# Adaptive-norm gated scan, gated feed-forward and top-2 mixture of experts

A Trainium2 kernel in raw Bass, and a series of changes to it. Each change is traced through the code, then its result is given.

The first `nc.Block` passes eight blocks of 512 tokens through a software pipeline: every engine runs `step` for r from 0 to 10, with r 4 to 7 inside a `Fori` loop of two trips, and `q.near(-d)` picks the block that each stage works on. The tensor engine multiplies and transposes into PSUM, the scalar engine evaluates activations, the vector engine normalizes, gates and routes, and gpsimd adds the remaining terms and scatters each token's row twice into the DRAM tensor `routed`. Buffers such as `rows` and `slot_i` hold two blocks, chosen by `q.par`, and explicit semaphore counts built from `q.v` and `q.half` order the pipeline's accesses. `scattered[0]` and `scattered[1]` each receive 16 from one padding store and then 128 for each block of their parity. The second `nc.Block` reads tiles of 128 rows from `routed`, applies the experts and adds the gated results.

## The inputs

The reference program's inputs, by name, type and shape:

~~~text
L0_attn_x: float32 [2, 2048, 256]
L0_attn_rms_mix_w: float32 [256]
L0_attn_rms_ffn_w: float32 [256]
L0_attn_Wg: float32 [256, 256]
L0_attn_bg: float32 [256]
L0_attn_Wv: float32 [256, 256]
L0_attn_bv: float32 [256]
L0_attn_Wd: float32 [256, 256]
L0_attn_bd: float32 [256]
L0_attn_W_gate: float32 [768, 256]
L0_attn_W_up: float32 [768, 256]
L0_attn_W_out: float32 [256, 768]
L0_ffn_router_w: float32 [256, 8]
L0_ffn_w1: float32 [8, 256, 704]
L0_ffn_v1: float32 [8, 256, 704]
L0_ffn_w2: float32 [8, 704, 256]
L0_ffn_bias: float32 [256]
L0_c: float32 [2, 256]
L0_wmod: float32 [256, 1536]
~~~

## The kernel

This version passes the check below. Parts that the changes do not touch are left out, as marked.

~~~python
from contextlib import ExitStack
import numpy as np
import concourse.bass as bass
from concourse import mybir
P = 128
B, S, D = 2, 2048, 256
T = B * S
KD = D // P
BLK = 512
TPB = BLK // P
NBLK = T // BLK
FA = 768
KFA = FA // P
E, F, TOPK = 8, 704, 2
KF = -(-F // P)
F_LAST = F - (KF - 1) * P
FH = F // 2
ROW = D + E + 1
REGION = T + P
ROWS = E * REGION + P
MOE_TILES = (TOPK * T + E * (P - 1)) // P
PAD_TILE = MOE_TILES
EXPW = KD * 2 * F + KF * D
EPS_LN, EPS_RMS = 1e-5, 1e-6
ALU = mybir.AluOpType
ACT = mybir.ActivationFunctionType
AX = mybir.AxisListType
F32, F32R = mybir.dt.float32, mybir.dt.float32r
BF16, I32, U32 = mybir.dt.bfloat16, mybir.dt.int32, mybir.dt.uint32
C_ID, C_TRI, C_IOTA, C_OFF, C_TOK, C_PAD = 0, P, 2 * P, 2 * P + TPB * E, 2 * P + TPB * E + E, 2 * P + TPB * E + E + B * TPB
C_TILE = C_PAD + 1
C_N = C_TILE + 1
V_BIAS, V_MIX, V_FFN, V_N = 0, 3 * KD, 4 * KD, 5 * KD
M_S1, M_A1, M_S2, M_A2, M_GBB, M_N = 0, 1, 2, 3, 4, 5
def constants():
# ... lines 36 to 39 left out
    c[:, C_IOTA:C_IOTA + TPB * E] = np.tile(np.arange(E), TPB)
# ... lines 41 to 47 left out
class Block512:
    def __init__(self, n, turn=None):
        self.n, self.turn = n, turn
        self.par = n % 2
        self.v = n if turn is None else turn * 2 + n
        self.half = n // 2 if turn is None else turn + n // 2
    def near(self, d):
        return Block512(self.n + d, self.turn)
def ring_plan(banks):
    order = []
    for r in range(NBLK + 2):
        if r >= 2:
            order += [("gu", r - 2, k) for k in range(2 * KFA)] + [("out", r - 2, k) for k in range(2)]
        if r < NBLK:
            order += [("gvd", r, k) for k in range(3 * KD)]
    return {u: (n % banks, order[n - banks] if n >= banks else None) for n, u in enumerate(order)}
def adaln_moe_kernel(nc, x, gvd_t, gu_t, out_t, vecs, cond_t, wmod, bias, router, w13, w2, consts, out):
    RING = 5
# ... lines 66 to 69 left out
    def at(name, shape, dt, offset=None):
        size = int(np.prod(shape[1:])) * (2 if dt == BF16 else 4)
        if offset is None:
            offset = place[0]
            place[0] = (offset + size + 31) // 32 * 32
        return nc.alloc_sbuf_tensor_at(name, shape, dt, offset=offset)
    with ctx:
        def sem(name):
            return ctx.enter_context(nc.semaphore(name))
        RES = 1
# ... lines 80 to 86 left out
        counts_i = at("counts_i", [P, E], I32)
        pad_rows = at("pad_rows", [P, ROW], F32)
        g_mark = at("g_mark", [P, 2], F32)
        place[0] = base + E * EXPW * 4
        x_moe = at("x_moe", [P, 2, ROW], F32)
        xT_moe = at("xT_moe", [P, 2, KD, P], F32)
# ... lines 93 to 97 left out
        tok_moe = at("tok_moe", [P, 2, 1], I32)
        assert place[0] <= top_at
        place[0] = base
        gvd_raw = at("gvd_raw", [P, KD, 3 * D], F32)
        assert place[0] <= base + RES * EXPW * 4
        place[0] = base + RES * EXPW * 4
        gvd_hi, gvd_lo = (at(f"gvd_{s}", [P, KD, 3 * D], F32R) for s in ("hi", "lo"))
        gu_hi, gu_lo = (at(f"gu_{s}", [P, KD, 2 * FA], F32R) for s in ("hi", "lo"))
        out_hi, out_lo = (at(f"out_{s}", [P, KFA, D], F32R) for s in ("hi", "lo"))
        hid_at = place[0]
        hid_hi, hid_lo = (at(f"hid_{s}", [P, KFA, BLK], F32R) for s in ("hi", "lo"))
        gu_raw = at("gu_raw", [P, KD, 2 * FA], F32, hid_at)
        wmod_sb = at("wmod_sb", [P, KD, 6 * D], F32, hid_at + KD * 2 * FA * 4)
        assert hid_at + 2 * KD * 2 * FA * 4 <= place[0]
        xnT_hi, xnT_lo = (at(f"xnT_{s}", [P, KD, BLK], F32R) for s in ("hi", "lo"))
        xn2T_hi, xn2T_lo = (at(f"xn2T_{s}", [P, KD, BLK], F32R) for s in ("hi", "lo"))
        mod = at("mod", [P, B, M_N, D], F32)
        x_sb = at("x_sb", [P, TPB, D], F32)
        x_again = at("x_again", [P, TPB, D], F32)
        h_sb = at("h_sb", [P, 2, TPB, D], F32)
        xa_sb = at("xa_sb", [P, 2, TPB, D], F32)
        g_raw = at("g_raw", [P, B * 2 * D], F32, place[0])
        xo_sb = at("xo_sb", [P, TPB, D], F32)
        xn_sb = at("xn_sb", [P, TPB, D], F32)
        sg_sb = at("sg_sb", [P, KD, BLK], F32)
        tv_sb = at("tv_sb", [P, KD, BLK], F32)
        dec_sb = at("dec_sb", [P, KD, BLK], F32)
        sig_sb = at("sig_sb", [P, 2, BLK], F32)
        gg_sb = at("gg_sb", [P, 2, BLK], F32)
        hf_sb = at("hf_sb", [P, 2, BLK], F32)
        rows = at("rows", [P, 2, TPB, ROW], F32)
        ct_rep = at("ct_rep", [P, KD * B, P], F32, place[0])
        hT_sb = at("hT_sb", [P, KD, BLK], F32)
        squares = at("squares", [P, TPB, D], F32)
        squares2 = at("squares2", [P, TPB, D], F32)
        vec = at("vec", [P, V_N], F32)
        rw_sb = at("rw_sb", [P, KD, E], F32)
        bias_row = at("bias_row", [P, D], F32)
        ct = at("ct", [P, KD, B], F32)
        ct_sig = at("ct_sig", [P, KD, B], F32)
        carry = at("carry", [P, B, KD], F32)
        tri = at("tri", [P, P], BF16)
        ones = at("ones", [P, P], BF16)
        ones_f = at("ones_f", [P, E], F32)
        minus_half = at("minus_half", [P, TPB], F32)
        stats = at("stats", [P, TPB, 6], F32)
        mv = at("mv", [P, TPB, 2], F32)
        ve = at("ve", [P, TPB], F32)
        rstd = at("rstd", [P, TPB], F32)
        ssq = at("ssq", [P, TPB], F32)
        ms = at("ms", [P, TPB], F32)
        rms = at("rms", [P, TPB], F32)
        ssq2 = at("ssq2", [P, TPB], F32)
        ms2 = at("ms2", [P, TPB], F32)
        rms2 = at("rms2", [P, TPB], F32)
# ... lines 153 to 158 left out
        ee = at("ee", [P, TPB, E], F32)
        pp = at("pp", [P, TPB, E], F32)
        top = at("top", [P, TPB, E], F32)
        top_i = at("top_i", [P, TPB, E], U32)
        top_f = at("top_f", [P, TPB, 2], F32)
        hot = at("hot", [P, 2, TPB, E], F32)
# ... lines 165 to 172 left out
        slot_i = at("slot_i", [P, 2, 2, TPB], I32)
        tok_f = at("tok_f", [P, B, TPB], F32)
        counts = at("counts", [P, E], F32)
        tiles_i = at("tiles_i", [P, E], I32)
        tiles_f = at("tiles_f", [P, E], F32)
        tiles_end = at("tiles_end", [P, E], F32)
        step_e = at("step_e", [P, E], F32)
        passed = at("passed", [P, E], F32)
        jump = at("jump", [P, E], F32)
        turn_mark = at("turn_mark", [P, 1], F32)
        tcol = at("tcol", [P, 2], F32)
        tcol2 = at("tcol2", [P, 3], F32)
        assert place[0] <= top_at, place[0] - top_at
        out_raw = h_sb
        ident = cn[:, C_ID:C_ID + P]
        ps = ctx.enter_context(nc.psum_tensor("ps", [P, 8, BLK], F32))
        tp = [ps[:, RING, :], ps[:, RING + 1, :]]
        rt = ps[:, RING + 2, :]
        logits = rt[:, 0:TPB * E].rearrange("p (i e) -> p i e", e=E)
        ranks = rt[:, 64:64 + TPB * E].rearrange("p (i e) -> p i e", e=E)
        total = rt[:, 128:128 + E]
        routed = nc.dram_tensor("routed", [ROWS, ROW], F32, kind="Internal").ap()
        xf = x.rearrange("b s d -> (b s) d")
        consts_in, mod_in, raw_in = sem("consts_in"), sem("mod_in"), [sem(f"raw_in{n}") for n in range(3)]
        small_ready = sem("small_ready")
        cond_sig, cond_act, cond_rep = sem("cond_sig"), sem("cond_act"), sem("cond_rep")
        mod_mm, mod_rows = sem("mod_mm"), sem("mod_rows")
# ... lines 200 to 202 left out
        bn, aggr, var_eps, rstd_r = sem("bn"), sem("aggr"), sem("var_eps"), sem("rstd_r")
        xh, h_scaled, h_ready = sem("xh"), sem("h_scaled"), sem("h_ready")
        ssq_r, ms_r, rms_r, xn_r = sem("ssq_r"), sem("ms_r"), sem("rms_r"), sem("xn_r")
        xnT_t, xnT_h, xnT_l = sem("xnT_t"), sem("xnT_h"), sem("xnT_l")
        gvd_mm, gvd_act = sem("gvd_mm"), sem("gvd_act")
        xs_r, dec_r, scanned, carried = sem("xs_r"), sem("dec_r"), sem("scanned"), sem("carried")
        sT_t, xa_r = sem("sT_t"), sem("xa_r")
        ssq2_r, ms2_r, rms2_r, xn2_r = sem("ssq2_r"), sem("ms2_r"), sem("rms2_r"), sem("xn2_r")
        xn2T_t, xn2T_h, xn2T_l = sem("xn2T_t"), sem("xn2T_h"), sem("xn2T_l")
        gu_mm = sem("gu_mm")
# ... lines 213 to 224 left out
        TABS = 10
# ... lines 226 to 228 left out
        def bank(kind, q, k):
            return ps[:, ring[kind, q.n, k][0], :]
# ... lines 231 to 240 left out
        def load_expert(eng, e):
# ... lines 242 to 247 left out
            eng.dma_start(experts[0:F_LAST, o + (KF - 1) * D:o + KF * D],
                          w2[e, (KF - 1) * P:F, :]).then_inc(experts_in, 16)
        def mark(g):
            g.tensor_tensor(g_mark[:, 0:1], cn[:, 0:1], cn[:, 0:1], ALU.add)
        def f32(ap):
            return ap.bitcast(F32)
        def body(step, stages):
            for r in range(4):
                step(r, None)
            with stages.Fori(0, 2, 1) as turn:
                step(4, turn)
                step(5, turn)
            for r in range(8, NBLK + 3):
                step(r, None)
        with nc.Block() as block:
            @block.sync
            def _(sp):
                def load_x(q):
                    if q.n >= 1:
                        sp.wait_ge(xh, q.v)
                    sp.dma_start(x_sb[:], xf[bass.ds(q.half * BLK + q.par * S, BLK), :]
                                 .rearrange("(i p) d -> p i d", p=P)).then_inc(x_in, 16)
                def load_x_again(q):
                    if q.n >= 1:
                        sp.wait_ge(base_out, q.v * 16)
                    sp.dma_start(x_again[:], xf[bass.ds(q.half * BLK + q.par * S, BLK), :]
                                 .rearrange("(i p) d -> p i d", p=P)).then_inc(x_again_in, 16)
                def store_base(q):
                    sp.wait_ge(base_r, q.v + 1)
                    sp.dma_start(out[bass.ds(q.half * BLK + q.par * S, BLK), :]
                                 .rearrange("(i p) d -> p i d", p=P), x_again[:]).then_inc(base_out, 16)
# ... lines 279 to 292 left out
                for e in range(RES):
                    load_expert(sp, e)
                def step(r, turn):
                    q = Block512(r, turn)
                    if r >= 3:
                        load_x_again(q.near(-3))
                    if r + 1 < NBLK:
                        load_x(q.near(1))
                    if r >= 3:
                        store_base(q.near(-3))
# ... lines 303 to 305 left out
            def _(pe):
                def three(dst, a_hi, a_lo, b_hi, b_lo, first, last):
                    pe.matmul(dst, a_hi, b_hi, start=first, stop=False)
                    pe.matmul(dst, a_lo, b_hi, start=False, stop=False)
                    return pe.matmul(dst, a_hi, b_lo, start=False, stop=last)
# ... lines 311 to 318 left out
                def xn_transposes(q):
                    pe.wait_ge(xn_r, q.v + 1)
                    for c in range(KD):
                        if q.n >= 1:
                            pe.wait_ge(xa_r, q.v * 2 - 1 + c)
                        for i in range(TPB):
                            mm = pe.transpose(tp[c][:, i * P:(i + 1) * P], xn_sb[:, i, c * P:(c + 1) * P], ident)
                        mm.then_inc(xnT_t, 1)
# ... lines 327 to 350 left out
                def xn2_transposes(q):
                    pe.wait_ge(xn2_r, q.v + 1)
                    for c in range(KD):
                        if q.n + 1 < NBLK:
                            pe.wait_ge(xnT_l, (q.v + 1) * KD + c + 1)
                        for i in range(TPB):
                            mm = pe.transpose(tp[c][:, i * P:(i + 1) * P], xn_sb[:, i, c * P:(c + 1) * P], ident)
                        mm.then_inc(xn2T_t, 1)
# ... lines 359 to 379 left out
                def h2_transposes(q):
                    pe.wait_ge(h2_ready, q.v + 1)
                    for c in range(KD):
                        pe.wait_ge(xn2T_l, (q.v + 1) * KD + c + 1 if q.n + 1 < NBLK else NBLK * KD)
                        for i in range(TPB):
                            mm = pe.transpose(tp[c][:, i * P:(i + 1) * P], rows[:, q.par, i, c * P:(c + 1) * P], ident)
                        mm.then_inc(hT_t, 1)
# ... lines 387 to 395 left out
                def rank_tokens(q):
                    pe.wait_ge(chosen_r, q.v + 1)
                    for i in range(TPB):
                        pe.matmul(ranks[:, i, :], tri[:], chosen_b[:, i, :], start=True, stop=False)
                        for j in range(i):
                            pe.matmul(ranks[:, i, :], ones[:], chosen_b[:, j, :], start=False, stop=False)
                        mm = pe.matmul(ranks[:, i, :], ones[:], seen_b[:], start=False, stop=True)
                    mm.then_inc(rank_mm, 1)
                def step(r, turn):
                    q = Block512(r, turn)
                    last, routing, ffn = q.near(-1), q.near(-3), q.near(-2)
# ... lines 407 to 436 left out
            def _(act):
# ... lines 438 to 442 left out
                    i = act.activation(gvd_hi[:, k, :], gvd_raw[:, k, :], ACT.Identity, scale=vec[:, V_MIX + k:V_MIX + k + 1])
                i.then_inc(w_hi, 1)
                act.wait_ge(raw_in[1], 16)
                for k in range(KD):
                    i = act.activation(gu_hi[:, k, :], gu_raw[:, k, :], ACT.Identity, scale=vec[:, V_FFN + k:V_FFN + k + 1])
                i.then_inc(w_hi, 1)
                act.wait_ge(raw_in[2], 16)
                act.activation(out_hi[:].rearrange("p k n -> p (k n)"),
                               out_raw[:].rearrange("p a i d -> p (a i d)")[:, 0:KFA * D], ACT.Identity).then_inc(w_hi, 1)
                def square_sums(q, squares, src, ready, count, dst, done):
                    act.wait_ge(ready, count)
                    for i in range(TPB):
                        a = act.activation(squares[:, i, :], src[:, i, :], ACT.Square, accum_out=dst[:, i:i + 1])
                    a.then_inc(done, 1)
                def front(q):
                    if q.n >= 1:
                        act.wait_ge(ms_r, q.v)
                    square_sums(q, squares, h_sb[:, q.par], h_ready, q.v + 1, ssq, ssq_r)
                def xn_hi(q):
                    for c in range(KD):
                        act.wait_ge(xnT_t, q.v * KD + c + 1)
                        if c == 0 and q.n >= 1:
                            act.wait_ge(gvd_mm, q.v * 3 * KD)
                        act.activation(xnT_hi[:, c, :], tp[c], ACT.Copy).then_inc(xnT_h, 1)
                def gvd_activations(q):
                    for n in range(3 * KD):
                        kind, c = n % 3, n // 3
                        act.wait_ge(gvd_mm, q.v * 3 * KD + n + 1)
                        if q.n >= 1 and kind == 0:
                            act.wait_ge(sT_t, q.v * 2)
                        if q.n >= 1 and kind == 1:
                            act.wait_ge(scanned, (q.v - 1) * KD + c + 1)
                        dst = (sg_sb, tv_sb, dec_sb)[kind]
                        act.activation(dst[:, c, :], bank("gvd", q, n), (ACT.Sigmoid, ACT.Tanh, ACT.Sigmoid)[kind],
                                       bias=vec[:, V_BIAS + kind * KD + c:V_BIAS + kind * KD + c + 1]).then_inc(gvd_act, 1)
                def middle(q):
                    if q.n >= 1:
                        act.wait_ge(ms2_r, q.v)
                    square_sums(q, squares2, xa_sb[:, q.par], xa_r, 2 * q.v + 2, ssq2, ssq2_r)
                def xn2_hi(q):
                    for c in range(KD):
                        act.wait_ge(xn2T_t, q.v * KD + c + 1)
                        if c == 0 and q.n >= 1:
                            act.wait_ge(gu_mm, q.v * 2 * KFA)
                        act.activation(xn2T_hi[:, c, :], tp[c], ACT.Copy).then_inc(xn2T_h, 1)
                def gate_sigmoid(q, m):
                    act.wait_ge(gu_mm, q.v * 2 * KFA + 2 * m + 1)
                    if q.n >= 1 or m >= 2:
                        act.wait_ge(gg_r, q.v * KFA + m - 1)
                    act.activation(sig_sb[:, m % 2, :], bank("gu", q, 2 * m), ACT.Sigmoid).then_inc(sig_r, 1)
                def hidden_hi(q, m):
                    act.wait_ge(hf_r, q.v * KFA + m + 1)
                    if m == 0 and q.n >= 1:
                        act.wait_ge(out_mm, q.v * 2)
                    act.activation(hid_hi[:, m, :], hf_sb[:, m % 2, :], ACT.Copy).then_inc(hid_h, 1)
                def h2_copy(q):
                    for c in range(KD):
                        act.wait_ge(hT_t, q.v * KD + c + 1)
                        if c == 0 and q.n >= 1:
                            act.wait_ge(logit_mm, q.v)
                        act.activation(hT_sb[:, c, :], tp[c], ACT.Copy).then_inc(hT_c, 1)
                def router_exp(q):
                    act.wait_ge(z_r, q.v + 1)
                    act.activation(ee[:], zz[:], ACT.Exp).then_inc(exp_r, 1)
                def step(r, turn):
                    q = Block512(r, turn)
                    last, routing, ffn = q.near(-1), q.near(-3), q.near(-2)
                    if r < NBLK and r < 2:
# ... lines 511 to 534 left out
            def _(v):
                def chain(counter, at_value):
                    n = [0]
                    def link(i):
                        n[0] += 1
                        i.then_inc(counter, 1)
                        v.wait_ge(counter, at_value + n[0])
                    return link
# ... lines 543 to 547 left out
                v.memset(seen_b[:], 0.0)
                v.memset(pad_rows[:], 0.0).then_inc(small_ready, 1)
                v.wait_ge(consts_in, 64)
                v.tensor_copy(tri[:], cn[:, C_TRI:C_TRI + P])
                v.tensor_copy(tok_f[:].rearrange("p b i -> p (b i)"), cn[:, C_TOK:C_TOK + B * TPB]).then_inc(small_ready, 1)
                v.wait_ge(small_ready, 2)
                v.tensor_copy(pad_rows[:, ROW - 1:ROW], cn[:, C_PAD:C_PAD + 1]).then_inc(small_ready, 1)
                v.wait_ge(cond_sig, 1)
                v.tensor_tensor(ct_sig[:], ct[:], ct_sig[:], ALU.mult).then_inc(cond_act, 1)
                v.wait_ge(cond_act, 1)
                v.tensor_copy(ct_rep[:], ct_sig[:].rearrange("p k b -> p (k b)").unsqueeze(2).to_broadcast([P, KD * B, P]))\
                    .then_inc(cond_rep, 1)
                v.wait_ge(mod_mm, 6)
                for b in range(B):
                    m = [ps[:, 3 * b + n // 2, (n % 2) * D:(n % 2 + 1) * D] for n in range(6)]
                    v.tensor_copy(mod[:, b, M_S1, :], m[0])
                    v.tensor_scalar(mod[:, b, M_A1, :], m[1], 1.0, None, ALU.add)
                    v.tensor_copy(g_raw[:, (2 * b) * D:(2 * b + 1) * D], m[2])
                    v.tensor_copy(mod[:, b, M_S2, :], m[3])
                    v.tensor_scalar(mod[:, b, M_A2, :], m[4], 1.0, None, ALU.add)
                    i = v.tensor_copy(g_raw[:, (2 * b + 1) * D:(2 * b + 2) * D], m[5])
                i.then_inc(mod_rows, 1)
                gf = gates[:].rearrange("p b g d -> p (b g d)")
                v.wait_ge(mod_rows, 1)
                v.scalar_tensor_tensor(gf, g_raw[:], -1.0, g_raw[:], ALU.mult, ALU.max).then_inc(mod_rows, 1)
                v.tensor_scalar(g_raw[:], g_raw[:], 0.0, 2.0, ALU.is_ge, ALU.mult).then_inc(mod_rows, 1)
                v.wait_ge(mod_rows, 3)
                v.tensor_scalar(gf, gf, 0.25, None, ALU.max).then_inc(mod_rows, 1)
                v.wait_ge(mod_rows, 4)
                v.scalar_tensor_tensor(gf, g_raw[:], -1.0, gf, ALU.add, ALU.mult).then_inc(mod_rows, 1)
                v.wait_ge(mod_rows, 5)
                for b in range(B):
                    i = v.tensor_tensor(mod[:, b, M_GBB, :], gates[:, b, 1, :], bias_row[:], ALU.mult)
                i.then_inc(mod_rows, 1)
                def row(b, m):
                    return mod[:, b, m, :].unsqueeze(1).to_broadcast([P, TPB, D])
                def front(q):
                    v.wait_ge(x_in, (q.v + 1) * 16)
                    for i in range(TPB):
                        v.bn_stats(stats[:, i, :], x_sb[:, i, :]).then_inc(bn, 1)
                    v.wait_ge(bn, (q.v + 1) * TPB)
                    v.memset(turn_mark[:], 0.0)
                    for i in range(TPB):
                        v.bn_aggr(mv[:, i, :], stats[:, i, :]).then_inc(aggr, 1)
                    v.wait_ge(aggr, (q.v + 1) * TPB)
                    v.tensor_scalar(ve[:], mv[:, :, 1], EPS_LN, None, ALU.add).then_inc(var_eps, 1)
                    v.wait_ge(rstd_r, q.v + 1)
                    for i in range(TPB):
                        a = v.tensor_scalar(h_sb[:, q.par, i, :], x_sb[:, i, :], mv[:, i, 0:1], rstd[:, i:i + 1],
                                            ALU.subtract, ALU.mult)
                    a.then_inc(xh, 1)
                    v.wait_ge(xh, q.v + 1)
                    v.tensor_tensor(h_sb[:, q.par], h_sb[:, q.par], row(q.par, M_A1), ALU.mult).then_inc(h_scaled, 1)
                def mean_square(q, src, ready, dst, done):
                    v.wait_ge(ready, q.v + 1)
                    v.tensor_scalar(dst[:], src[:], 1.0 / D, EPS_RMS, ALU.mult, ALU.add).then_inc(done, 1)
                def xn(q):
                    mean_square(q, ssq, ssq_r, ms, ms_r)
                    v.wait_ge(rms_r, q.v + 1)
                    if q.n >= 2:
                        v.wait_ge(xn2T_t, (q.v - 1) * KD)
                    for i in range(TPB):
                        a = v.tensor_scalar(xn_sb[:, i, :], h_sb[:, q.par, i, :], rms[:, i:i + 1], None, ALU.mult)
                    a.then_inc(xn_r, 1)
                def xn_lo(q):
                    for c in range(KD):
                        v.wait_ge(xnT_h, q.v * KD + c + 1)
                        v.tensor_tensor(xnT_lo[:, c, :], tp[c], f32(xnT_hi[:, c, :]), ALU.subtract).then_inc(xnT_l, 1)
                def scan(q):
# ... lines 617 to 625 left out
                    for c in range(KD):
                        v.wait_ge(scanned, q.v * KD + c + 1)
                        v.tensor_copy(carry[:, q.par, c:c + 1], sg_sb[:, c, BLK - 1:BLK]).then_inc(carried, 1)
                def add_state(q):
                    for u in range(2):
                        v.wait_ge(sT_t, q.v * 2 + u + 1)
                        t = slice(2 * u, 2 * u + 2)
                        v.tensor_tensor(xa_sb[:, q.par, t, :], tp[u].rearrange("p (i d) -> p i d", d=D),
                                        h_sb[:, q.par, t, :], ALU.add).then_inc(xa_r, 1)
                def xn2(q):
                    mean_square(q, ssq2, ssq2_r, ms2, ms2_r)
                    v.wait_ge(rms2_r, q.v + 1)
                    v.wait_ge(xnT_t, (q.v + 2) * KD if q.n + 1 < NBLK else NBLK * KD)
                    for i in range(TPB):
                        a = v.tensor_scalar(xn_sb[:, i, :], xa_sb[:, q.par, i, :], rms2[:, i:i + 1], None, ALU.mult)
                    a.then_inc(xn2_r, 1)
                def xn2_lo(q):
                    for c in range(KD):
                        v.wait_ge(xn2T_h, q.v * KD + c + 1)
                        v.tensor_tensor(xn2T_lo[:, c, :], tp[c], f32(xn2T_hi[:, c, :]), ALU.subtract).then_inc(xn2T_l, 1)
                def hidden(q, m):
                    v.wait_ge(sig_r, q.v * KFA + m + 1)
                    v.tensor_tensor(gg_sb[:, m % 2, :], bank("gu", q, 2 * m), sig_sb[:, m % 2, :], ALU.mult).then_inc(gg_r, 1)
                    v.wait_ge(gu_mm, q.v * 2 * KFA + 2 * m + 2)
                    if q.n >= 1 or m >= 2:
                        v.wait_ge(hid_l, q.v * KFA + m - 1)
                    v.wait_ge(gg_r, q.v * KFA + m + 1)
                    v.tensor_tensor(hf_sb[:, m % 2, :], bank("gu", q, 2 * m + 1), gg_sb[:, m % 2, :], ALU.mult).then_inc(hf_r, 1)
                def add_ffn(q):
                    if q.n >= 1:
                        v.wait_ge(x1_r, q.v)
                    for u in range(2):
                        v.wait_ge(out_mm, q.v * 2 + u + 1)
                        t = slice(2 * u, 2 * u + 2)
                        v.tensor_tensor(xo_sb[:, t, :], bank("out", q, u).rearrange("p (i d) -> p i d", d=D),
                                        xa_sb[:, q.par, t, :], ALU.add).then_inc(xo_r, 1)
                def gate_xo(q):
                    v.wait_ge(xo_r, (q.v + 1) * 2)
                    v.tensor_tensor(xo_sb[:], xo_sb[:], gates[:, q.par, 0, :].unsqueeze(1).to_broadcast([P, TPB, D]),
                                    ALU.mult).then_inc(xg_r, 1)
                def norm2(q):
                    v.wait_ge(x1_r, q.v + 1)
                    for i in range(TPB):
                        v.bn_stats(stats2[:, i, :], x_again[:, i, :]).then_inc(bn2, 1)
                    v.wait_ge(bn2, (q.v + 1) * TPB)
                    v.memset(turn_mark[:], 0.0)
                    for i in range(TPB):
                        v.bn_aggr(mv2[:, i, :], stats2[:, i, :]).then_inc(aggr2, 1)
                    v.wait_ge(aggr2, (q.v + 1) * TPB)
                    v.tensor_scalar(ve2[:], mv2[:, :, 1], EPS_LN, None, ALU.add).then_inc(var_eps2, 1)
                    v.wait_ge(rstd2_r, q.v + 1)
                    if q.n >= 1:
                        v.wait_ge(scattered[q.par], q.half * 32 * TPB + 16)
                    for i in range(TPB):
                        a = v.tensor_scalar(rows[:, q.par, i, 0:D], x_again[:, i, :], mv2[:, i, 0:1], rstd2[:, i:i + 1],
                                            ALU.subtract, ALU.mult)
                    a.then_inc(xh2, 1)
                    v.wait_ge(xh2, q.v + 1)
                    r = rows[:, q.par, :, 0:D]
                    v.tensor_tensor(r, r, row(q.par, M_A2), ALU.mult).then_inc(h2_scaled, 1)
                ROUTE = 11
                def top2(q):
                    v.wait_ge(logit_mm, q.v + 1)
                    link = chain(route, q.v * ROUTE)
                    link(v.tensor_reduce(mx[:], logits, AX.X, ALU.max))
                    v.tensor_tensor(zz[:], logits, mx[:].unsqueeze(2).to_broadcast([P, TPB, E]), ALU.subtract).then_inc(z_r, 1)
                    v.wait_ge(exp_r, q.v + 1)
                    link(v.tensor_reduce(mx[:], ee[:], AX.X, ALU.add))
                    link(v.reciprocal(mx[:], mx[:]))
                    link(v.tensor_tensor(pp[:], ee[:], mx[:].unsqueeze(2).to_broadcast([P, TPB, E]), ALU.mult))
                    v.tensor_copy(rows[:, q.par, :, D + E], tok_f[:, q.par, :])
                    for i in range(TPB):
                        a = v.max(top[:, i, :], pp[:, i, :])
                    link(a)
                    v.tensor_scalar(tok_f[:, q.par, :], tok_f[:, q.par, :], float(BLK), None, ALU.add)
                    for i in range(TPB):
                        a = v.max_index(top_i[:, i, :], top[:, i, :], pp[:, i, :])
                    link(a)
                    link(v.tensor_copy(top_f[:], top_i[:, :, 0:2]))
                    iota = cn[:, C_IOTA:C_IOTA + TPB * E].rearrange("p (i e) -> p i e", e=E)
                    for k in range(2):
                        link(v.tensor_tensor(hot[:, k], iota, top_f[:, :, k:k + 1].to_broadcast([P, TPB, E]), ALU.is_equal))
                    link(v.tensor_tensor(chosen[:], hot[:, 0], hot[:, 1], ALU.add))
                    link(v.tensor_copy(chosen_b[:], chosen[:]))
                    v.tensor_tensor(rows[:, q.par, :, D:D + E], chosen[:], pp[:], ALU.mult).then_inc(chosen_r, 1)
                SLOT = 5
                def slots(q):
                    v.wait_ge(rank_mm, q.v + 1)
                    link = chain(slot_steps, q.v * SLOT)
                    link(v.tensor_tensor(pos[:], ranks, cn[:, C_OFF:C_OFF + E].unsqueeze(1).to_broadcast([P, TPB, E]), ALU.add))
                    for k in range(2):
                        i = v.tensor_tensor(pos_k[:, k], pos[:], hot[:, k], ALU.mult)
                    link(i)
                    link(v.tensor_reduce(slot_f[:], pos_k[:], AX.X, ALU.add))
                    if q.n >= 1:
                        v.wait_ge(scattered[q.par], q.half * 32 * TPB + 16)
                    v.tensor_copy(slot_i[:, q.par], slot_f[:])
                    link(v.tensor_reduce(seen_add[:], chosen[:].rearrange("p i e -> p e i"), AX.X, ALU.add))
                    link(v.tensor_tensor(seen[:], seen[:], seen_add[:], ALU.add))
                    v.tensor_copy(seen_b[:], seen[:]).then_inc(slots_r, 1)
                def step(r, turn):
                    q = Block512(r, turn)
                    last, routing, ffn = q.near(-1), q.near(-3), q.near(-2)
                    if r >= 3:
                        gate_xo(routing)
# ... lines 731 to 794 left out
            def _(g):
                def power(dst, src):
                    return g.tensor_tensor(dst[:], src[:], minus_half[:], ALU.pow)
                def row(b, m):
                    return mod[:, b, m, :].unsqueeze(1).to_broadcast([P, TPB, D])
                def front(q):
                    g.wait_ge(var_eps, q.v + 1)
                    power(rstd, ve).then_inc(rstd_r, 1)
                    g.wait_ge(h_scaled, q.v + 1)
                    g.tensor_tensor(h_sb[:, q.par], h_sb[:, q.par], row(q.par, M_S1), ALU.add).then_inc(h_ready, 1)
                def rms1(q):
                    g.wait_ge(ms_r, q.v + 1)
                    power(rms, ms).then_inc(rms_r, 1)
                def rms_2(q):
                    g.wait_ge(ms2_r, q.v + 1)
                    power(rms2, ms2).then_inc(rms2_r, 1)
                def gated_value(q):
                    for c in range(KD):
                        g.wait_ge(gvd_act, q.v * 3 * KD + 3 * c + 2)
                        g.tensor_tensor(tv_sb[:, c, :], sg_sb[:, c, :], tv_sb[:, c, :], ALU.mult).then_inc(xs_r, 1)
                def hidden_lo(q, m):
                    g.wait_ge(hid_h, q.v * KFA + m + 1)
                    g.tensor_tensor(hid_lo[:, m, :], hf_sb[:, m % 2, :], f32(hid_hi[:, m, :]), ALU.subtract).then_inc(hid_l, 1)
                def late(q):
# ... lines 819 to 821 left out
                    g.wait_ge(var_eps2, q.v + 1)
                    power(rstd2, ve2).then_inc(rstd2_r, 1)
                    g.wait_ge(h2_scaled, q.v + 1)
                    r = rows[:, q.par, :, 0:D]
                    g.tensor_tensor(r, r, row(q.par, M_S2), ALU.add).then_inc(h2_ready, 1)
                    g.wait_ge(x1_r, q.v + 1)
                    g.tensor_tensor(x_again[:], x_again[:], row(q.par, M_GBB), ALU.add).then_inc(base_r, 1)
                def scatter(q):
                    g.wait_ge(slots_r, q.v + 1)
                    mark(g)
                    for i in range(TPB):
                        for k in range(2):
                            g.indirect_dma_start(routed, bass.IndirectOffsetOnAxis(ap=slot_i[:, q.par, k, i:i + 1], axis=0),
                                                 rows[:, q.par, i, :], None)\
                                .then_inc(scattered[q.par], 16)
                def step(r, turn):
                    q = Block512(r, turn)
                    last, routing, ffn = q.near(-1), q.near(-3), q.near(-2)
                    if r >= 3:
# ... lines 841 to 845 left out
                            hidden_lo(ffn, m)
                        if m == 0 and r < NBLK:
                            rms1(q)
                        if m == 3 and 1 <= r <= NBLK:
                            rms_2(last)
                    if r >= 3:
                        scatter(routing)
                    if r < NBLK:
                        gated_value(q)
                g.wait_ge(small_ready, 3)
                g.dma_start(routed[E * REGION:ROWS, :], pad_rows[:]).then_inc(scattered[0], 16)
                g.dma_start(out[T:T + P, :], pad_rows[:, 0:D]).then_inc(scattered[1], 16)
                g.wait_ge(mod_rows, 6)
                body(step, g)
                for b in range(2):
                    g.wait_ge(scattered[b], NBLK // 2 * 32 * TPB + 16)
        rows_in = [sem("rows_in0"), sem("rows_in1")]
        xT_t, xT_c, a_mm, b_mm, gelu_r, hid_r = (sem(n) for n in ("xT_t", "xT_c", "a_mm", "b_mm", "gelu_r", "hid_r"))
        hidT_t, hidT_c0, hidT_c1, y_mm, y_r = (sem(n) for n in ("hidT_t", "hidT_c0", "hidT_c1", "y_mm", "y_r"))
        gate_steps, gates_r, y_sum, added = sem("gate_steps"), sem("gates_r"), sem("y_sum"), sem("added")
        TAB_EXPERT, TAB_ROW, TAB_LOADED = 0, 1, 2
        PS_Y, PS_HT, PS_XT = 4, 5, 7
        y_ps, xT_ps = ps[:, PS_Y, 0:D], ps[:, PS_XT, 0:KD * P]
        class Tile:
            def __init__(self, n, turn=None):
                self.n, self.turn, self.par = n, turn, n % 2
                self.v = n if turn is None else turn * 2 + n
                self.half = n // 2 if turn is None else turn + n // 2
            def near(self, d):
                return Tile(self.n + d, self.turn)
        def tiles(engine, first, step, last):
            first(Tile(0))
            step(Tile(1))
            step(Tile(2))
            with engine.Fori(0, (MOE_TILES - 3) // 2, 1) as turn:
                step(Tile(3, turn))
                step(Tile(4, turn))
            last(Tile(MOE_TILES - 1))
        assert (MOE_TILES - 3) % 2 == 0
        def entry(eng, which, t, top):
            return eng.value_load(tab[which:which + 1, bass.ds(t.v, 1)], min_val=0, max_val=top)
        with nc.Block() as block:
            @block.sync
            def _(sp):
                def load_rows(t):
                    row = entry(sp, TAB_ROW, t, E * REGION)
                    if t.n >= 2:
                        sp.wait_ge(gates_r, t.v - 1)
                        sp.wait_ge(xT_t, t.v - 1)
                    sp.dma_start(x_moe[:, t.par, :], routed[bass.ds(row, P), :]).then_inc(rows_in[t.par], 16)
                for e in range(E):
                    n = sp.value_load(counts_i[0:1, e:e + 1], min_val=0, max_val=T)
                    sp.dma_start(routed[bass.ds(n + e * REGION, P), :], pad_rows[:]).then_inc(pads_out, 16)
                sp.wait_ge(pads_out, E * 16)
                load_rows(Tile(0))
                load_rows(Tile(1))
                for e in range(RES, E):
                    load_expert(sp, e)
                load_rows(Tile(2))
                load_rows(Tile(3))
                with sp.Fori(0, (MOE_TILES - 3) // 2, 1) as turn:
                    load_rows(Tile(4, turn))
                    load_rows(Tile(5, turn))
            @block.tensor
            def _(pe):
                def x_transposes(t):
                    pe.wait_ge(rows_in[t.par], t.half * 16 + 16)
                    if t.n >= 1:
                        pe.wait_ge(xT_c, t.v)
                    for k in range(KD):
                        mm = pe.transpose(xT_ps[:, k * P:(k + 1) * P], x_moe[:, t.par, k * P:(k + 1) * P], ident)
                    mm.then_inc(xT_t, 1)
# ... lines 918 to 955 left out
                def first(t):
                    x_transposes(t)
                    first_products(t)
                    x_transposes(t.near(1))
                    hid_transposes(t)
                def step(t):
                    first_products(t)
                    second_product(t.near(-1))
                    x_transposes(t.near(1))
                    hid_transposes(t)
# ... lines 966 to 968 left out
                def copy_xT(t):
                    act.wait_ge(xT_t, t.v + 1)
                    if t.n >= 2:
                        act.wait_ge(b_mm, t.v - 1)
                    act.activation(xT_moe[:, t.par].rearrange("p k n -> p (k n)"), xT_ps, ACT.Copy).then_inc(xT_c, 1)
                def gelu(t):
                    act.wait_ge(a_mm, t.v + 1)
                    if t.n >= 1:
                        act.wait_ge(hid_r, t.v)
                    act.activation(gelu_moe[:], ps[:, 0:2, 0:FH], ACT.Gelu).then_inc(gelu_r, 1)
                def copy_hidT(t):
                    act.wait_ge(hidT_t, t.v + 1)
                    if t.n >= 1:
                        act.wait_ge(y_mm, t.v)
                    act.activation(hidT_moe[:, 0:4, :].rearrange("p k n -> p (k n)"), ps[:, PS_HT, :], ACT.Copy)\
                        .then_inc(hidT_c0, 1)
                def first(t):
                    copy_xT(t)
                    step(t)
                def step(t):
                    gelu(t)
                    copy_xT(t.near(1))
                    copy_hidT(t)
                tiles(act, first, step, lambda t: None)
            @block.vector
            def _(v):
                def take_gates(t):
                    e = entry(v, TAB_EXPERT, t, E - 1)
                    g, tok = gate_moe[:, t.par, :], x_moe[:, t.par, D + E:D + E + 1]
                    v.wait_ge(rows_in[t.par], t.half * 16 + 16)
                    v.tensor_scalar(g[:, 1:2], tok, float(S), None, ALU.is_ge)
                    v.tensor_copy(g[:, 0:1], x_moe[:, t.par, bass.ds(e + D, 1)]).then_inc(gate_steps, 1)
# ... lines 1001 to 1007 left out
                def multiply(t):
                    v.wait_ge(gelu_r, t.v + 1)
                    v.wait_ge(b_mm, t.v + 1)
                    if t.n >= 1:
                        v.wait_ge(hidT_t, t.v)
                    v.tensor_tensor(hid_moe[:].rearrange("p (h n) -> p h n", h=2), ps[:, 2:4, 0:FH], gelu_moe[:],
                                    ALU.mult).then_inc(hid_r, 1)
# ... lines 1015 to 1023 left out
                def copy_hidT(t):
                    v.wait_ge(hidT_t, t.v + 1)
                    v.tensor_copy(hidT_moe[:, 4, :], ps[:, PS_HT + 1, 0:P])
                    v.tensor_copy(hidT_moe[0:F_LAST, 5, :], ps[0:F_LAST, PS_HT + 1, P:2 * P]).then_inc(hidT_c1, 1)
                def first(t):
                    take_gates(t)
                    multiply(t)
                    copy_hidT(t)
                def step(t):
                    take_gates(t)
                    multiply(t)
                    gate_y(t.near(-1))
                    copy_hidT(t)
# ... lines 1037 to 1052 left out
def kernel(**inputs):
# ... lines 1054 to 1074 left out
    args = [nc.dram_tensor(k, v.shape, mybir.dt.from_np(v.dtype), kind="ExternalInput").ap() for k, v in arrays.items()]
    out = nc.dram_tensor("out_rows", (T + P, D), F32, kind="ExternalOutput").ap()
# ... lines 1077 to 1080 left out
~~~

## The check

Each version is built for the chip and then run in the instruction-level simulator with its race detector on. The run must end, and the outputs must be finite and agree with the reference within bounds. A version can fail by a data race (a PSUM bank conflict among them), a semaphore race, a deadlock, NaN or inf, wrong values, a read of memory that it has not written, or a refusal by the build. The simulator fills memory that was never written with NaN and refuses most reads of bytes that still belong to an earlier tile.

## Change 1, to the kernel above

~~~diff
--- before.py
+++ after.py
@@ -674,8 +674,8 @@
                     v.wait_ge(aggr2, (q.v + 1) * TPB)
                     v.tensor_scalar(ve2[:], mv2[:, :, 1], EPS_LN, None, ALU.add).then_inc(var_eps2, 1)
                     v.wait_ge(rstd2_r, q.v + 1)
-                    if q.n >= 1:
-                        v.wait_ge(scattered[q.par], q.half * 32 * TPB + 16)
+                    if q.n >= 2 or q.turn is not None:
+                        v.wait_ge(scattered[q.par], q.half * 32 * TPB)
                     for i in range(TPB):
                         a = v.tensor_scalar(rows[:, q.par, i, 0:D], x_again[:, i, :], mv2[:, i, 0:1], rstd2[:, i:i + 1],
                                             ALU.subtract, ALU.mult)
@@ -683,7 +683,7 @@
                     v.wait_ge(xh2, q.v + 1)
                     r = rows[:, q.par, :, 0:D]
                     v.tensor_tensor(r, r, row(q.par, M_A2), ALU.mult).then_inc(h2_scaled, 1)
-                ROUTE = 11
+                ROUTE = 10 + 2 * TPB
                 def top2(q):
                     v.wait_ge(logit_mm, q.v + 1)
                     link = chain(route, q.v * ROUTE)
@@ -693,14 +693,10 @@
                     link(v.tensor_reduce(mx[:], ee[:], AX.X, ALU.add))
                     link(v.reciprocal(mx[:], mx[:]))
                     link(v.tensor_tensor(pp[:], ee[:], mx[:].unsqueeze(2).to_broadcast([P, TPB, E]), ALU.mult))
-                    v.tensor_copy(rows[:, q.par, :, D + E], tok_f[:, q.par, :])
-                    for i in range(TPB):
-                        a = v.max(top[:, i, :], pp[:, i, :])
-                    link(a)
-                    v.tensor_scalar(tok_f[:, q.par, :], tok_f[:, q.par, :], float(BLK), None, ALU.add)
-                    for i in range(TPB):
-                        a = v.max_index(top_i[:, i, :], top[:, i, :], pp[:, i, :])
-                    link(a)
+                    for i in range(TPB):
+                        link(v.max(top[:, i, :], pp[:, i, :]))
+                    for i in range(TPB):
+                        link(v.max_index(top_i[:, i, :], top[:, i, :], pp[:, i, :]))
                     link(v.tensor_copy(top_f[:], top_i[:, :, 0:2]))
                     iota = cn[:, C_IOTA:C_IOTA + TPB * E].rearrange("p (i e) -> p i e", e=E)
                     for k in range(2):
~~~

It changes the guard of the `scattered` wait in `norm2` and lowers its count by 16, drops from `top2` the `tok_f` copy into `rows` and its advance, links each `max` and `max_index`, and sets `ROUTE` to `10 + 2 * TPB`. Two things are to be checked: whether `ROUTE` equals the number of links `top2` makes per block, and whether column `D + E` of `rows` holds token numbers before `scatter`.

In the edited `top2` the `link` calls number four up to `pp`, four for `max`, four for `max_index`, one for `top_f`, two for `hot`, one for `chosen` and one for `chosen_b`: 17. `ROUTE` is 10 + 2 * 4 = 18. Block 0 waits for 1 to 17 and passes. In block 1 the first link raises `route` to 18 and waits for 19, so the vector queue stalls there.

A row of `rows` has 256 + 8 + 1 = 265 columns. `norm2` and `late` write `0:D`, and `top2` writes `D:D + E`. The writer of column `D + E`, `v.tensor_copy(rows[:, q.par, :, D + E], tok_f[:, q.par, :])`, is gone, yet `scatter` sends all of `rows[:, q.par, i, :]`.

Block 0's `slots` reads `hot` and `chosen`, which hold one block, so it precedes block 1's `top2`. Block 0's `scatter` therefore starts before the stall, and before block 2's `norm2` waits for 128 of 144. Its first indirect DMA reads a column of `rows` that was never written.

Verdict: it reads memory that it has not written, or goes out of bounds.

Result: the version read memory that it had not written, or went out of bounds.

~~~text
RuntimeError: Attempt to read data for sbuf tensor rows_93 (id: 50) accessed memory that's partially uninitialized
~~~

## Change 2, to the kernel above

~~~diff
--- before.py
+++ after.py
@@ -586,7 +586,6 @@
                     for i in range(TPB):
                         v.bn_stats(stats[:, i, :], x_sb[:, i, :]).then_inc(bn, 1)
                     v.wait_ge(bn, (q.v + 1) * TPB)
-                    v.memset(turn_mark[:], 0.0)
                     for i in range(TPB):
                         v.bn_aggr(mv[:, i, :], stats[:, i, :]).then_inc(aggr, 1)
                     v.wait_ge(aggr, (q.v + 1) * TPB)
@@ -668,7 +667,6 @@
                     for i in range(TPB):
                         v.bn_stats(stats2[:, i, :], x_again[:, i, :]).then_inc(bn2, 1)
                     v.wait_ge(bn2, (q.v + 1) * TPB)
-                    v.memset(turn_mark[:], 0.0)
                     for i in range(TPB):
                         v.bn_aggr(mv2[:, i, :], stats2[:, i, :]).then_inc(aggr2, 1)
                     v.wait_ge(aggr2, (q.v + 1) * TPB)
~~~

It removes the `turn_mark` memset that stood between the `bn` wait and `bn_aggr` in `front`, and between the `bn2` wait and `bn_aggr` in `norm2`. Two things are to be checked: whether the waits on `bn` and `bn2` alone order the writes of `stats` and `stats2` before `bn_aggr` reads them, and whether no other instruction or semaphore count depends on the `turn_mark` memsets.

Each of a block's four `bn_stats` carries `.then_inc(bn, 1)`, and the wait asks for `(q.v + 1) * TPB`: 4 for block 0, 32 for block 7. The next block's `bn_stats` stand later on the same queue, so the count is reached only by all four writes of `stats`. `bn2` counts the writes of `stats2` in the same way. The Trainium skill, page "VectorE: DVE Perf Modes", says that the drain between two operations does not make a same-engine read after write safe, and that a semaphore does. That semaphore wait now stands directly before `bn_aggr`. The waits on `aggr` and `aggr2` hold the next overwrite of the statistics behind the reads.

The memset wrote `turn_mark`, while `bn_aggr` reads `stats` or `stats2` and writes `mv` or `mv2`. It carried no `then_inc`, so no count moves and no engine had an increment of it to wait for. The allocation of `turn_mark` stays, so later offsets are unchanged. Both places hold.

Verdict: it passes the check.

Result: the version passed the check.

## Change 3, to the kernel above

~~~diff
--- before.py
+++ after.py
@@ -674,8 +674,8 @@
                     v.wait_ge(aggr2, (q.v + 1) * TPB)
                     v.tensor_scalar(ve2[:], mv2[:, :, 1], EPS_LN, None, ALU.add).then_inc(var_eps2, 1)
                     v.wait_ge(rstd2_r, q.v + 1)
-                    if q.n >= 1:
-                        v.wait_ge(scattered[q.par], q.half * 32 * TPB + 16)
+                    if q.n >= 2 or q.turn is not None:
+                        v.wait_ge(scattered[q.par], q.half * 32 * TPB)
                     for i in range(TPB):
                         a = v.tensor_scalar(rows[:, q.par, i, 0:D], x_again[:, i, :], mv2[:, i, 0:1], rstd2[:, i:i + 1],
                                             ALU.subtract, ALU.mult)
@@ -717,8 +717,8 @@
                         i = v.tensor_tensor(pos_k[:, k], pos[:], hot[:, k], ALU.mult)
                     link(i)
                     link(v.tensor_reduce(slot_f[:], pos_k[:], AX.X, ALU.add))
-                    if q.n >= 1:
-                        v.wait_ge(scattered[q.par], q.half * 32 * TPB + 16)
+                    if q.n >= 2 or q.turn is not None:
+                        v.wait_ge(scattered[q.par], q.half * 32 * TPB)
                     v.tensor_copy(slot_i[:, q.par], slot_f[:])
                     link(v.tensor_reduce(seen_add[:], chosen[:].rearrange("p i e -> p e i"), AX.X, ALU.add))
                     link(v.tensor_tensor(seen[:], seen[:], seen_add[:], ALU.add))
@@ -858,7 +858,7 @@
                 g.wait_ge(mod_rows, 6)
                 body(step, g)
                 for b in range(2):
-                    g.wait_ge(scattered[b], NBLK // 2 * 32 * TPB + 16)
+                    g.wait_ge(scattered[b], NBLK // 2 * 32 * TPB)
         rows_in = [sem("rows_in0"), sem("rows_in1")]
         xT_t, xT_c, a_mm, b_mm, gelu_r, hid_r = (sem(n) for n in ("xT_t", "xT_c", "a_mm", "b_mm", "gelu_r", "hid_r"))
         hidT_t, hidT_c0, hidT_c1, y_mm, y_r = (sem(n) for n in ("hidT_t", "hidT_c0", "hidT_c1", "y_mm", "y_r"))
@@ -896,7 +896,9 @@
                 for e in range(E):
                     n = sp.value_load(counts_i[0:1, e:e + 1], min_val=0, max_val=T)
                     sp.dma_start(routed[bass.ds(n + e * REGION, P), :], pad_rows[:]).then_inc(pads_out, 16)
-                sp.wait_ge(pads_out, E * 16)
+                sp.dma_start(routed[E * REGION:ROWS, :], pad_rows[:]).then_inc(pads_out, 16)
+                sp.dma_start(out[T:T + P, :], pad_rows[:, 0:D]).then_inc(pads_out, 16)
+                sp.wait_ge(pads_out, (E + 2) * 16)
                 load_rows(Tile(0))
                 load_rows(Tile(1))
                 for e in range(RES, E):
~~~

It lowers every `scattered` wait by 16, changes the guard of those in `norm2` and `slots`, and adds two `pad_rows` stores on the sync queue counted by `pads_out`. Two things are to be checked: whether each `scattered` count is reached only after all the scatters it stands for have landed, and whether all stores to the tails of `routed` and `out` are ordered with each other.

`scattered[0]` still receives 16 from the gpsimd store to `routed[E * REGION:ROWS, :]`, which the diff leaves in place. Block 0's `scatter` adds eight indirect DMAs of 16, so 144 arrive before block 2 is scattered. For block 2 `q.half` is 1, and `norm2` now waits for 1 * 32 * 4 = 128. The store with seven scatters gives 128, and so do eight scatters without the store. The wait does not establish which have landed, and `norm2` then overwrites `rows[:, 0, i, 0:D]` while the eighth scatter may still read it.

The sync queue repeats both tail stores, and its wait of (8 + 2) * 16 = 160 counts only its own ten stores. The gpsimd pair is counted in `scattered`, where 128, 256, 384 and 512 can each be met with or without the tail store's 16, so no such wait establishes which of the DMAs it counts have landed.

`slots` and the closing waits carry the same shortfall of 16. `slots` of block 2 needs `rank_mm`, downstream of `norm2`, and the closing waits follow `body`. The wait in `norm2` is the first ambiguous one.

Verdict: it fails with a semaphore race.

Result: the version failed with a semaphore race.

~~~text
SemaphoreRace: DVE (I-3375) waits for semaphore $173 scattered0 >= 128, which can be met by Pool (I-3969) (incremented it to 16), Pool (I-4051) (incremented it to 32), Pool (I-4054) (incremented it to 48), Pool (I-4057) (incremented it to 64), Pool (I-4060) (incremented it to 80), Pool (I-4063) (incremented it to 96), Pool (I-4066) (incremented it to 112), Pool (I-4069) (incremented it to 128) and also by Pool (I-4051) (incremented it to 32), Pool (I-4054) (incremented it to 48), Pool (I-4057) (incremented it to 64), Pool (I-4060) (incremented it to 80), Pool (I-4063) (incremented it to 96), Pool (I-4066) (incremented it to 112), Pool (I-4069) (incremented it to 128), Pool (I-4072) (incremented it to 144): on hardware the wait may pass after either.
~~~

## Change 4, to the kernel above

~~~diff
--- before.py
+++ after.py
@@ -116,7 +116,6 @@
         x_again = at("x_again", [P, TPB, D], F32)
         h_sb = at("h_sb", [P, 2, TPB, D], F32)
         xa_sb = at("xa_sb", [P, 2, TPB, D], F32)
-        g_raw = at("g_raw", [P, B * 2 * D], F32, place[0])
         xo_sb = at("xo_sb", [P, TPB, D], F32)
         xn_sb = at("xn_sb", [P, TPB, D], F32)
         sg_sb = at("sg_sb", [P, KD, BLK], F32)
@@ -126,15 +125,15 @@
         gg_sb = at("gg_sb", [P, 2, BLK], F32)
         hf_sb = at("hf_sb", [P, 2, BLK], F32)
         rows = at("rows", [P, 2, TPB, ROW], F32)
-        ct_rep = at("ct_rep", [P, KD * B, P], F32, place[0])
         hT_sb = at("hT_sb", [P, KD, BLK], F32)
-        squares = at("squares", [P, TPB, D], F32)
-        squares2 = at("squares2", [P, TPB, D], F32)
+        junk = at("junk", [P, D], F32)
         vec = at("vec", [P, V_N], F32)
         rw_sb = at("rw_sb", [P, KD, E], F32)
         bias_row = at("bias_row", [P, D], F32)
         ct = at("ct", [P, KD, B], F32)
         ct_sig = at("ct_sig", [P, KD, B], F32)
+        ct_rep = at("ct_rep", [P, KD * B, P], F32)
+        g_raw = at("g_raw", [P, B * 2 * D], F32)
         carry = at("carry", [P, B, KD], F32)
         tri = at("tri", [P, P], BF16)
         ones = at("ones", [P, P], BF16)
@@ -182,7 +181,7 @@
         turn_mark = at("turn_mark", [P, 1], F32)
         tcol = at("tcol", [P, 2], F32)
         tcol2 = at("tcol2", [P, 3], F32)
-        assert place[0] <= top_at, place[0] - top_at
+        assert place[0] <= top_at
         out_raw = h_sb
         ident = cn[:, C_ID:C_ID + P]
         ps = ctx.enter_context(nc.psum_tensor("ps", [P, 8, BLK], F32))
@@ -449,15 +448,15 @@
                 act.wait_ge(raw_in[2], 16)
                 act.activation(out_hi[:].rearrange("p k n -> p (k n)"),
                                out_raw[:].rearrange("p a i d -> p (a i d)")[:, 0:KFA * D], ACT.Identity).then_inc(w_hi, 1)
-                def square_sums(q, squares, src, ready, count, dst, done):
+                def square_sums(q, src, ready, count, dst, done):
                     act.wait_ge(ready, count)
                     for i in range(TPB):
-                        a = act.activation(squares[:, i, :], src[:, i, :], ACT.Square, accum_out=dst[:, i:i + 1])
+                        a = act.activation(junk[:], src[:, i, :], ACT.Square, accum_out=dst[:, i:i + 1])
                     a.then_inc(done, 1)
                 def front(q):
                     if q.n >= 1:
                         act.wait_ge(ms_r, q.v)
-                    square_sums(q, squares, h_sb[:, q.par], h_ready, q.v + 1, ssq, ssq_r)
+                    square_sums(q, h_sb[:, q.par], h_ready, q.v + 1, ssq, ssq_r)
                 def xn_hi(q):
                     for c in range(KD):
                         act.wait_ge(xnT_t, q.v * KD + c + 1)
@@ -478,7 +477,7 @@
                 def middle(q):
                     if q.n >= 1:
                         act.wait_ge(ms2_r, q.v)
-                    square_sums(q, squares2, xa_sb[:, q.par], xa_r, 2 * q.v + 2, ssq2, ssq2_r)
+                    square_sums(q, xa_sb[:, q.par], xa_r, 2 * q.v + 2, ssq2, ssq2_r)
                 def xn2_hi(q):
                     for c in range(KD):
                         act.wait_ge(xn2T_t, q.v * KD + c + 1)
@@ -674,8 +673,8 @@
                     v.wait_ge(aggr2, (q.v + 1) * TPB)
                     v.tensor_scalar(ve2[:], mv2[:, :, 1], EPS_LN, None, ALU.add).then_inc(var_eps2, 1)
                     v.wait_ge(rstd2_r, q.v + 1)
-                    if q.n >= 1:
-                        v.wait_ge(scattered[q.par], q.half * 32 * TPB + 16)
+                    if q.n >= 2 or q.turn is not None:
+                        v.wait_ge(scattered[q.par], q.half * 32 * TPB)
                     for i in range(TPB):
                         a = v.tensor_scalar(rows[:, q.par, i, 0:D], x_again[:, i, :], mv2[:, i, 0:1], rstd2[:, i:i + 1],
                                             ALU.subtract, ALU.mult)
@@ -717,8 +716,8 @@
                         i = v.tensor_tensor(pos_k[:, k], pos[:], hot[:, k], ALU.mult)
                     link(i)
                     link(v.tensor_reduce(slot_f[:], pos_k[:], AX.X, ALU.add))
-                    if q.n >= 1:
-                        v.wait_ge(scattered[q.par], q.half * 32 * TPB + 16)
+                    if q.n >= 2 or q.turn is not None:
+                        v.wait_ge(scattered[q.par], q.half * 32 * TPB)
                     v.tensor_copy(slot_i[:, q.par], slot_f[:])
                     link(v.tensor_reduce(seen_add[:], chosen[:].rearrange("p i e -> p e i"), AX.X, ALU.add))
                     link(v.tensor_tensor(seen[:], seen[:], seen_add[:], ALU.add))
@@ -852,13 +851,11 @@
                         scatter(routing)
                     if r < NBLK:
                         gated_value(q)
-                g.wait_ge(small_ready, 3)
-                g.dma_start(routed[E * REGION:ROWS, :], pad_rows[:]).then_inc(scattered[0], 16)
-                g.dma_start(out[T:T + P, :], pad_rows[:, 0:D]).then_inc(scattered[1], 16)
+                g.wait_ge(small_ready, 1)
                 g.wait_ge(mod_rows, 6)
                 body(step, g)
                 for b in range(2):
-                    g.wait_ge(scattered[b], NBLK // 2 * 32 * TPB + 16)
+                    g.wait_ge(scattered[b], NBLK // 2 * 32 * TPB)
         rows_in = [sem("rows_in0"), sem("rows_in1")]
         xT_t, xT_c, a_mm, b_mm, gelu_r, hid_r = (sem(n) for n in ("xT_t", "xT_c", "a_mm", "b_mm", "gelu_r", "hid_r"))
         hidT_t, hidT_c0, hidT_c1, y_mm, y_r = (sem(n) for n in ("hidT_t", "hidT_c0", "hidT_c1", "y_mm", "y_r"))
@@ -896,7 +893,9 @@
                 for e in range(E):
                     n = sp.value_load(counts_i[0:1, e:e + 1], min_val=0, max_val=T)
                     sp.dma_start(routed[bass.ds(n + e * REGION, P), :], pad_rows[:]).then_inc(pads_out, 16)
-                sp.wait_ge(pads_out, E * 16)
+                sp.dma_start(routed[E * REGION:ROWS, :], pad_rows[:]).then_inc(pads_out, 16)
+                sp.dma_start(out[T:T + P, :], pad_rows[:, 0:D]).then_inc(pads_out, 16)
+                sp.wait_ge(pads_out, (E + 2) * 16)
                 load_rows(Tile(0))
                 load_rows(Tile(1))
                 for e in range(RES, E):
~~~

It replaces `squares` and `squares2` with one `junk` buffer, gives `ct_rep` and `g_raw` their own space, moves two `pad_rows` stores to the sync queue, and adjusts the `scattered`, `small_ready` and `pads_out` waits. Two things are to be checked: whether successive `ACT.Square` writes to `junk` may follow each other without a wait, and whether every `scattered` count matches the increments that remain.

`square_sums` issues `act.activation(junk[:], src[:, i, :], ACT.Square, accum_out=dst[:, i:i + 1])` four times. `junk` is `[P, D]`, so all four write the same 256 columns, where `squares[:, i, :]` gave each its own. The only wait, `act.wait_ge(ready, count)`, stands before the loop, and only the last activation increments `done`. Between i = 0 and i = 1 there is neither an increment nor a wait, and issue order on the scalar queue is not completion. The second write of `junk` in block 0's `front` is thus unordered with the first, which is a data race.

`junk` is only an output, and the sums go to separate columns of `dst`, so no value that is used depends on the order of these writes; the race detector refuses them all the same.

With the gpsimd tail stores removed, each `scattered` semaphore receives exactly 8 * 16 = 128 per block of its parity. `norm2` and `slots` wait for `q.half` * 128 and the closing waits for 512, which are full totals. Ten sync stores give 160 on `pads_out`. The counts hold, and the check stops at `junk`.

Verdict: it fails with a data race.

Result: the version failed with a data race.

~~~text
RaceCondition: Single-core race (core 0)
WRITE(junk_94) without proper synchronization with prior op WRITE(junk_94) which is Activation instruction #7, but this WRITE is only synchronized with Activation instructions through #6.
Prior Instruction I-2028 : ACT Activation wait:S[h_ready]>=1 out=[dt.float32@junk_94_set:[[256, 128], [1, 256]], dt.float32@ssq_111_set:[[4, 128], [1, 1]]] in=[dt.float32@h_sb_82_set:[[2048, 128], [1, 256]], 0, 1, 0] func=ActivationFunctionType.Square 
Current Instruction I-2029 : ACT Activation out=[dt.float32@junk_94_set:[[256, 128], [1, 256]], dt.float32@ssq_111_set+1:[[4, 128], [1, 1]]] in=[dt.float32@h_sb_82_set+256:[[2048, 128], [1, 256]], 0, 1, 0] func=ActivationFunctionType.Square 
~~~

## Change 5, to the kernel above

~~~diff
--- before.py
+++ after.py
@@ -717,8 +717,8 @@
                         i = v.tensor_tensor(pos_k[:, k], pos[:], hot[:, k], ALU.mult)
                     link(i)
                     link(v.tensor_reduce(slot_f[:], pos_k[:], AX.X, ALU.add))
-                    if q.n >= 1:
-                        v.wait_ge(scattered[q.par], q.half * 32 * TPB + 16)
+                    if q.n >= 2 or q.turn is not None:
+                        v.wait_ge(scattered[q.par], q.half * 32 * TPB)
                     v.tensor_copy(slot_i[:, q.par], slot_f[:])
                     link(v.tensor_reduce(seen_add[:], chosen[:].rearrange("p i e -> p e i"), AX.X, ALU.add))
                     link(v.tensor_tensor(seen[:], seen[:], seen_add[:], ALU.add))
@@ -828,7 +828,6 @@
                     g.tensor_tensor(x_again[:], x_again[:], row(q.par, M_GBB), ALU.add).then_inc(base_r, 1)
                 def scatter(q):
                     g.wait_ge(slots_r, q.v + 1)
-                    mark(g)
                     for i in range(TPB):
                         for k in range(2):
                             g.indirect_dma_start(routed, bass.IndirectOffsetOnAxis(ap=slot_i[:, q.par, k, i:i + 1], axis=0),
~~~

It lowers the `scattered` wait in `slots` by 16, changes its guard, and removes `mark(g)` from `scatter`. Two things are to be checked: whether earlier indirect DMAs have finished with `slot_i[:, q.par]` when `slots` rewrites it, and whether the wait on `slots_r` alone orders the writes of `slot_i` and `rows` before the indirect DMAs read them.

`norm2` keeps `v.wait_ge(scattered[q.par], q.half * 32 * TPB + 16)`. That is the tail store's 16 plus 128 for every earlier block of the parity: 144 at block 2, 400 at block 6. Passing it proves that all those indirect DMAs have landed, so they are done with `slot_i[:, q.par]`. On the same vector queue `slots` comes later: `norm2` gives `h2_scaled`, `late` then gives `h2_ready` for `h2_transposes`, and `slots` waits on `rank_mm` at the end of that chain. Its lowered wait, 128 at block 2, lies below a count already proved, and this block's scatters cannot start before `slots_r`. Blocks 0 and 1 have no predecessor in their half.

After the copy into `slot_i`, two linked instructions complete, each waited for on `slot_steps`, before the `seen_b` copy increments `slots_r`. Columns `0:D` of `rows` are final at `h2_ready`, the rest at `chosen_r`, and `rank_tokens` and `slots` follow both. `mark` wrote only `g_mark` and incremented nothing. The wait on `slots_r` orders both operands.

Verdict: it passes the check.

Result: the version passed the check.
